# Start-up fills of the second phase (layers 2 and 3), with the engine hand-offs that follow them

A Trainium2 kernel in raw Bass, reviewed for correctness before it was run.

## The reference

~~~python
import numpy as np
import jax
import jax.numpy as jnp
def _softmax(x, axis=-1):
    return jax.nn.softmax(x, axis=axis)
def _gelu(x):
    return jax.nn.gelu(x, approximate=True)
def _silu(x):
    return jax.nn.silu(x)
def _sigmoid(x):
    return jax.nn.sigmoid(x)
def _layernorm(x, axis=-1, eps=1e-5):
    m = jnp.mean(x, axis=axis, keepdims=True)
    v = jnp.var(x, axis=axis, keepdims=True)
    return (x - m) / jnp.sqrt(v + eps)
def _scatter_add(tgt, idx, src, axis=0):
    return tgt.at[idx].add(src)
def _segment_sum(src, seg, n):
    return jax.ops.segment_sum(src, seg, n)
kernel_name = 'mk_conv_preact_d4_conv_nchw16_832dc0'
def setup_inputs(seed: int = 0):
    np.random.seed(seed)
    _w = jnp.asarray
    def _rec_inputs():
        import jax
        import jax.numpy as jnp
        _gk = jax.random.key(seed)
        x = -7.109e-05 + 0.9999 * jax.random.normal(jax.random.fold_in(_gk, 1), (8, 16, 512, 512), jnp.float32)
        return x
    x = _rec_inputs()
    def _L0_conv_setup():
        import jax, jax.numpy as jnp
        import numpy as np
        OUT_CHANNELS = 16
        IN_CHANNELS = 16
        EPS = 1e-08
        NEG_SLOPE = 0.1
        key = jax.random.key(seed)
        k1, _ = jax.random.split(key)
        x = jax.random.normal(k1, (16, IN_CHANNELS, 512, 512), dtype=jnp.float32)
        pattern = jnp.array([0, 1, 0, 0, 1, 0, 0, 1, 0, 0, 1, 0, 0, 1, 0, 0], dtype=jnp.float32)
        w = pattern - 0.01
        b = jnp.zeros((1,), dtype=jnp.float32)
        return {'x': x, 'w': w, 'b': b}
    _L0_conv_all = _L0_conv_setup()
    _L0_conv_in = {k: v for k, v in _L0_conv_all.items() if k in ('w', 'b', )}
    del _L0_conv_all
    def _L1_conv_setup():
        import jax, jax.numpy as jnp
        import numpy as np
        from jax import lax
        K = 3
        P = 1
        _CONV_PAD = K - 1 - P
        def _rconv(a, w):
            return lax.conv_general_dilated(a, w, window_strides=(1, 1), padding=[(_CONV_PAD, _CONV_PAD), (_CONV_PAD, _CONV_PAD)], dimension_numbers=('NCHW', 'OIHW', 'NCHW'))
        key = jax.random.key(seed)
        k1, k2, k3, k4, k5 = jax.random.split(key, 5)
        N, C_IN, C_OUT, H, W = (8, 16, 16, 512, 512)
        x = jax.random.normal(k1, (N, C_IN, H, W), dtype=jnp.float32)
        scale = 1.0 / np.sqrt(C_IN * K * K)
        w_real = jax.random.normal(k2, (C_IN, C_OUT, K, K), dtype=jnp.float32) * scale
        w_imag = jax.random.normal(k3, (C_IN, C_OUT, K, K), dtype=jnp.float32) * scale
        b_real = jax.random.normal(k4, (C_OUT,), dtype=jnp.float32) * scale
        b_imag = jax.random.normal(k5, (C_OUT,), dtype=jnp.float32) * scale
        return {'x': x, 'w_real': w_real, 'w_imag': w_imag, 'b_real': b_real, 'b_imag': b_imag}
    _L1_conv_all = _L1_conv_setup()
    _L1_conv_in = {k: v for k, v in _L1_conv_all.items() if k in ('w_real', 'w_imag', 'b_real', 'b_imag', )}
    del _L1_conv_all
    def _L2_conv_setup():
        import jax, jax.numpy as jnp
        from jax import lax
        import numpy as np
        ACTBIT = 8
        B, CIN, COUT, H, W, K = (32, 16, 16, 256, 256, 3)
        key = jax.random.key(seed)
        k1, k2, k3, k4 = jax.random.split(key, 4)
        x = jax.random.normal(k1, (B, CIN, H, W), dtype=jnp.float32)
        weight_int8 = jnp.round(jnp.clip(jax.random.normal(k2, (COUT, CIN, K, K)) * 40.0, -127.0, 127.0)).astype(jnp.float32)
        delta = jax.random.randint(k3, (COUT,), -8, -4).astype(jnp.float32)
        scale_weight = jnp.exp2(delta).astype(jnp.float32)
        bias = jax.random.normal(k4, (COUT,), dtype=jnp.float32)
        return {'x': x, 'weight_int8': weight_int8, 'scale_weight': scale_weight, 'bias': bias}
    _L2_conv_all = _L2_conv_setup()
    _L2_conv_in = {k: v for k, v in _L2_conv_all.items() if k in ('weight_int8', 'scale_weight', 'bias', )}
    del _L2_conv_all
    def _L3_conv_setup():
        import jax, jax.numpy as jnp
        import numpy as np
        K_SIZE = 3
        PAD = K_SIZE // 2
        def _diag_L(n, k):
            half = k // 2
            d = np.zeros(n, dtype=np.float32)
            d[:half] = 1.0
            d[n - half:] = 1.0
            if 2 * half < k:
                d[half] = 1.0
            return d
        def _circular_pad(w, H, W, k, p):
            w = jnp.roll(jnp.pad(jnp.flip(w, -1), ((0, 0), (0, 0), (0, 0), (0, W - k))), -p, axis=-1)
            w = jnp.roll(jnp.pad(jnp.flip(w, -2), ((0, 0), (0, 0), (0, H - k), (0, 0))), -p, axis=-2)
            return w
        key = jax.random.key(seed)
        kx, kw = jax.random.split(key)
        x = jax.random.normal(kx, (16, 16, 256, 256), dtype=jnp.float32)
        weight = jax.random.normal(kw, (16, 16, 3, 3), dtype=jnp.float32) * (2.0 / (16 * 9)) ** 0.5
        return {'x': x, 'weight': weight}
    _L3_conv_all = _L3_conv_setup()
    _L3_conv_in = {k: v for k, v in _L3_conv_all.items() if k in ('weight', )}
    del _L3_conv_all
    return {
        "x": x,
        "L0_conv_w": _L0_conv_in["w"],
        "L0_conv_b": _L0_conv_in["b"],
        "L1_conv_w_real": _L1_conv_in["w_real"],
        "L1_conv_w_imag": _L1_conv_in["w_imag"],
        "L1_conv_b_real": _L1_conv_in["b_real"],
        "L1_conv_b_imag": _L1_conv_in["b_imag"],
        "L2_conv_weight_int8": _L2_conv_in["weight_int8"],
        "L2_conv_scale_weight": _L2_conv_in["scale_weight"],
        "L2_conv_bias": _L2_conv_in["bias"],
        "L3_conv_weight": _L3_conv_in["weight"],
    }
def reference(x, L0_conv_w, L0_conv_b, L1_conv_w_real, L1_conv_w_imag, L1_conv_b_real, L1_conv_b_imag, L2_conv_weight_int8, L2_conv_scale_weight, L2_conv_bias, L3_conv_weight):
    import jax
    import jax.numpy as jnp
    def _L0_conv_ref(x, w, b):
        import jax, jax.numpy as jnp
        import numpy as np
        OUT_CHANNELS = 16
        IN_CHANNELS = 16
        EPS = 1e-08
        NEG_SLOPE = 0.1
        W2 = jnp.stack([jnp.roll(w, o) for o in range(OUT_CHANNELS)])
        y = jnp.einsum('bchw,oc->bohw', x, W2) + b[0]
        y = jnp.where(y >= 0, y, NEG_SLOPE * y)
        mn = jnp.min(y, axis=(2, 3), keepdims=True)
        mx = jnp.max(y, axis=(2, 3), keepdims=True)
        return (y - mn) / (mx - mn + EPS)
    def _L1_conv_ref(x, w_real, w_imag, b_real, b_imag):
        import jax, jax.numpy as jnp
        import numpy as np
        from jax import lax
        K = 3
        P = 1
        _CONV_PAD = K - 1 - P
        def _rconv(a, w):
            return lax.conv_general_dilated(a, w, window_strides=(1, 1), padding=[(_CONV_PAD, _CONV_PAD), (_CONV_PAD, _CONV_PAD)], dimension_numbers=('NCHW', 'OIHW', 'NCHW'))
        X = jnp.fft.rfftn(x, axes=(-2, -1), norm='backward')
        Xr, Xi = (jnp.real(X), jnp.imag(X))
        wr = jnp.transpose(jnp.flip(w_real, axis=(-2, -1)), (1, 0, 2, 3))
        wi = jnp.transpose(jnp.flip(w_imag, axis=(-2, -1)), (1, 0, 2, 3))
        Yr = _rconv(Xr, wr) - _rconv(Xi, wi) + b_real[:, None, None]
        Yi = _rconv(Xr, wi) + _rconv(Xi, wr) + b_imag[:, None, None]
        Y = lax.complex(Yr, Yi)
        return jnp.fft.irfftn(Y, axes=(-2, -1), norm='backward')
    def _L2_conv_ref(x, weight_int8, scale_weight, bias):
        import jax, jax.numpy as jnp
        from jax import lax
        import numpy as np
        ACTBIT = 8
        B, CIN, COUT, H, W, K = (32, 16, 16, 256, 256, 3)
        n = 2.0 ** (ACTBIT - 1) - 1.0
        x_cl = jnp.transpose(x, (0, 2, 3, 1))
        scale_input = jnp.max(jnp.abs(x_cl)) / 2.0 ** (ACTBIT - 1)
        x_q = jnp.round(jnp.clip(x_cl / scale_input, -n, n))
        w_hwio = jnp.transpose(weight_int8, (2, 3, 1, 0))
        acc = lax.conv_general_dilated(x_q, w_hwio, window_strides=(1, 1), padding=((1, 1), (1, 1)), dimension_numbers=('NHWC', 'HWIO', 'NHWC'))
        out = acc * (scale_input * scale_weight) + bias
        return jnp.transpose(out, (0, 3, 1, 2))
    def _L3_conv_ref(x, weight):
        import jax, jax.numpy as jnp
        import numpy as np
        K_SIZE = 3
        PAD = K_SIZE // 2
        def _diag_L(n, k):
            half = k // 2
            d = np.zeros(n, dtype=np.float32)
            d[:half] = 1.0
            d[n - half:] = 1.0
            if 2 * half < k:
                d[half] = 1.0
            return d
        def _circular_pad(w, H, W, k, p):
            w = jnp.roll(jnp.pad(jnp.flip(w, -1), ((0, 0), (0, 0), (0, 0), (0, W - k))), -p, axis=-1)
            w = jnp.roll(jnp.pad(jnp.flip(w, -2), ((0, 0), (0, 0), (0, H - k), (0, 0))), -p, axis=-2)
            return w
        B, Ci, H, W = x.shape
        k, p = (K_SIZE, PAD)
        w_pad = _circular_pad(weight, H, W, k, p)
        dL = jnp.asarray(np.outer(_diag_L(H, k), _diag_L(W, k)))
        Lw = jnp.fft.fft2(w_pad * dL)
        Kx = jnp.fft.ifft2(x, norm='ortho')
        z = jnp.einsum('oihw,bihw->bohw', Lw, Kx)
        y = jnp.fft.fft2(z, norm='ortho')
        return jnp.real(y).astype(x.dtype)
    def _gn(v, G=8, eps=1e-5):
        B_, C_, H_, W_ = v.shape
        g = v.reshape(B_, G, C_ // G, H_, W_)
        m = jnp.mean(g, axis=(2, 3, 4), keepdims=True)
        s = jnp.var(g, axis=(2, 3, 4), keepdims=True)
        return ((g - m) / jnp.sqrt(s + eps)).reshape(v.shape)
    def _ln_c(v, eps=1e-6):
        m = jnp.mean(v, axis=1, keepdims=True)
        s = jnp.var(v, axis=1, keepdims=True)
        return (v - m) / jnp.sqrt(s + eps)
    def _ln_t(v, eps=1e-5):
        m = jnp.mean(v, axis=-1, keepdims=True)
        s = jnp.var(v, axis=-1, keepdims=True)
        return (v - m) / jnp.sqrt(s + eps)
    def _to_tokens(v):
        B_, C_, H_, W_ = v.shape
        return v.reshape(B_, C_, H_ * W_).transpose(0, 2, 1)
    def _from_tokens(t, like):
        B_, C_, H_, W_ = like.shape
        return t.transpose(0, 2, 1).reshape(B_, C_, H_, W_)
    x = x + _L0_conv_ref(_gn(x), L0_conv_w, L0_conv_b)
    x = x + _L1_conv_ref(_gn(x), L1_conv_w_real, L1_conv_w_imag, L1_conv_b_real, L1_conv_b_imag)
    x = x + _L2_conv_ref(_gn(x), L2_conv_weight_int8, L2_conv_scale_weight, L2_conv_bias)
    x = x + _L3_conv_ref(_gn(x), L3_conv_weight)
    return x
_drawn_inputs = setup_inputs
def setup_inputs(seed=0):
    import zlib
    import numpy as np
    out = dict(_drawn_inputs(seed))
    spreads = {}
    factors = {'L1_conv_b_real': 186.525, 'L1_conv_b_imag': 200.0}
    for name, (base, spread) in spreads.items():
        noise = np.random.default_rng([zlib.crc32(name.encode()), seed]).standard_normal(out[name].shape)
        drawn = base * np.exp(spread * noise) if base else spread * noise
        out[name] = jnp.asarray(drawn.astype(out[name].dtype))
    for name, factor in factors.items():
        out[name] = (out[name] * factor).astype(out[name].dtype)
    return out
~~~

## The kernel before

This version failed with a data race:

~~~text
RaceCondition: Serialization hazard (Pool instruction with Q7 core 6 writing SBUF partitions 96-111 then Pool instruction with Q7 core 0 writing SBUF partitions 96-111): the earlier instruction is Pool instruction #2692 and engine Pool is only synchronized with Pool instructions through #2688 when the current instruction issues; two Q7 cores both reading, or both writing, the same 16 SBUF partitions at the same time can corrupt data and hang the Pool engine (seen on trn2 hardware). Make the Pool engine wait for the earlier instruction's completion before it issues the current one.
Earlier instruction:
I-5856 :  PL Memset out=[dt.float16@one_h_set:[[1, 128], [1, 1]]] mode=Const constant=15360  update:S[pads2_ready]++1
Current instruction:
I-5857 :  PL Memset out=[dt.float16@xhalo_set+394752:[[4112, 2], [1, 4112]]] mode=Const constant=20480  update:S[pads2_ready]++1
~~~

Parts that the change does not touch are left out, as marked.

~~~python
import concourse.bass as bass
from concourse import mybir
from contextlib import ExitStack
import numpy as np
C, H, W = 16, 512, 512
BANDS = 8
J = H // BANDS
P = 128
ITEMS = J + 1
HALF = W // 2
NE = HALF // 2 + 1
NO = HALF // 2
XH = NO + NE + 1
HB = BANDS // 2
HP = P // 2
GB = 3 * HP
GW = 2 * 3 * GB
X_SCALE = 32.0
F_SCALE = 64.0
G_SCALE = 8.0
XH_SCALE = 1.0 / G_SCALE
Y_SCALE = 1.0
I_SCALE = 2.0 ** 14
EDGE_G = 2.0
EDGE_XH_SCALE = 2.0 ** -8
EDGE_Y_SCALE = EDGE_XH_SCALE * EDGE_G * G_SCALE
R_SCALE = 0.125
W_SCALE = 256.0
MAGIC = 1.5 * 2.0 ** 23
# ... lines 30 to 99 left out
def program(nc, x, w0, b0, w1r, w1i, b1r, b1i, w2, sw2, b2, w3, out):
    f32, f16 = mybir.dt.float32, mybir.dt.float16
    ALU = mybir.AluOpType
    ACT = mybir.ActivationFunctionType
    AX = mybir.AxisListType.X
    B = x.shape[0]
    consts = {k: nc.inline_tensor(v, name="c_" + k).ap() for k, v in tables().items()}
    gscr = nc.dram_tensor("row_weights", (ITEMS, P, GW), f16, kind="Internal").ap()
    x2s = nc.dram_tensor("after_layer1", (B, H, C, W), f32, kind="Internal").ap()
    ctx = ExitStack()
    with ctx:
        def sb(name, shape, dt=f32, c=ctx):
            return c.enter_context(nc.sbuf_tensor(name, shape, dt))
        def ps(name, shape, c=ctx):
            return c.enter_context(nc.psum_tensor(name, shape, f32))
        def sem(name, c=ctx):
            return c.enter_context(nc.semaphore(name))
        X = sb("X", [P, J, 2, HALF])
# ... lines 118 to 130 left out
        with ExitStack() as p1:
# ... lines 132 to 153 left out
            with ExitStack() as p0:
# ... lines 155 to 189 left out
                def spread_lo(k, t):
                    return nc.gpsimd.tensor_tensor(
                        gbuf[:, k, t, 3 * GB:GW].rearrange("p (x s o) -> p x s o", s=HB, o=C),
                        comph[:, k, 1, t].rearrange("p (x o) -> p x o", o=C).unsqueeze(2).broadcast_to([P, 9, HB, C]),
# ... lines 194 to 196 left out
                with nc.Block() as block:
# ... lines 198 to 229 left out
                    def _(dve):
# ... lines 231 to 294 left out
                        links[0] = c0 + 10 * (J // 4)
                    @block.gpsimd
                    def _(pool):
                        pool.wait_ge(masks_ready, 1)
# ... lines 299 to 304 left out
            with ExitStack() as pm:
# ... lines 306 to 371 left out
                tile_stats = s_("tile_stats")
                pads_ready = s_("pads_ready")
                SMALL = 6
                Z_CREDIT = 4
                NEXT = 10
                AHEAD = J + 6 - NEXT
                block = pm.enter_context(nc.Block())
                @block.sync
                def _(sp):
# ... lines 381 to 425 left out
                    sp.wait_ge(loaded, (B + 1) * J * 16)
                @block.gpsimd
                def _(pool):
                    nc.gpsimd.memset(sumw[:, :, :, :], 0.0).then_inc(pads_ready, 1)
                    nc.gpsimd.memset(xh[:, :, :, :, :], 0.0).then_inc(pads_ready, 1)
                    pool.wait_ge(pads_ready, 2)
                    for k in range(2):
                        m = nc.gpsimd.tensor_tensor(sumw[:, k, 4], chanmask[:, :], trig[:, 0, 0:1].broadcast_to([P, C]), ALU.mult)
                    m.then_inc(pads_ready, 1)
                    def root(b, n):
                        pool.wait_ge(var_ready, b * 3 + n + 1)
                        nc.gpsimd.tensor_tensor(rstd[:, :], var[:, 1:2], half_pow[:, :], ALU.pow).then_inc(rstd_done, 1)
                    def sum_weights(b, j, k, first):
                        if not first:
                            pool.wait_ge(sum_done, b * J + j - 1)
                        nc.gpsimd.tensor_tensor(sumw[:, k, 0:3],
                                                chanmask[:, :].unsqueeze(1).broadcast_to([P, 3, C]),
                                                trig[:, j].unsqueeze(2).broadcast_to([P, 3, C]), ALU.mult).then_inc(sumw_ready, 1)
                    def folded(b, i, k):
                        pool.wait_ge(xn_ready, b * ITEMS + i + 1)
                        nc.gpsimd.tensor_tensor(fold[:, k, 0:HALF], xn[:, k, 0:HALF], xn[:, k, HALF:W], ALU.add)
                        nc.gpsimd.tensor_tensor(fold[:, k, HALF:W], xn[:, k, 0:HALF], xn[:, k, HALF:W],
                                                ALU.subtract).then_inc(fold_ready, 1)
                    def odd_part(b, i, k):
                        j = i - 1
                        pool.wait_ge(z_free, b * ITEMS + i + 1)
                        nc.gpsimd.tensor_tensor(X[:, j, 0], X[:, j, 0], zo[:, k], ALU.add)
                        nc.gpsimd.tensor_tensor(X[:, j, 1], X[:, j, 1], zo[:, k], ALU.subtract).then_inc(x2_ready, 1)
                    with pool.Fori(0, B) as b:
                        root(b, 0)
# ... lines 456 to 471 left out
                def _(act):
# ... lines 473 to 503 left out
                    def step(b, i, k4, on):
# ... lines 505 to 512 left out
                        if on(1):
                            act.wait_ge(f_done, b * ITEMS + i)
                            scale = (EDGE_XH_SCALE / F_SCALE if isinstance(i, int) and i == 1
                                     else XH_SCALE / (X_SCALE * F_SCALE))
                            nc.scalar.activation(xh[:, o, 0, :, 1:XH], pF[:, :, 0:XH - 1], ACT.Copy, scale=scale).then_inc(xh_hi, 1)
                        if on(5) and not (isinstance(i, int) and i == 5):
                            squares2(b, i - 6, k4)
                        if on(2):
                            act.wait_ge(yt_done, b * ITEMS + i - 1)
                            nc.scalar.activation(yt[:, k, 0].rearrange("p (n h m) -> p n h m", h=2, m=HP),
                                                 pY[:, :, 0:HALF].rearrange("p h (n m) -> p n h m", m=HP),
                                                 ACT.Copy).then_inc(yt_hi, 1)
                    act.wait_ge(pads_ready, 3)
                    act.sem_inc(sq_done, 4)
                    act.sem_inc(sq2_done, 4)
# ... lines 528 to 552 left out
                def _(pe):
# ... lines 554 to 646 left out
                    def i_group(i, k4):
                        g = groups["g"]
                        return g if k4 >= 2 else g - 1
                    pe.wait_ge(pads_ready, 3)
                    with pe.Fori(0, B) as b:
                        small(b, 0, pS[:, 0:2], gmean1[:, :], mv[:, :])
# ... lines 653 to 680 left out
                def _(dve):
# ... lines 682 to 720 left out
                    def step(link, b, i, k, on, more_stats):
# ... lines 722 to 733 left out
                        if on(1):
                            dve.wait_ge(xh_hi, q + i)
                            scale = (EDGE_XH_SCALE / F_SCALE if isinstance(i, int) and i == 1
                                     else XH_SCALE / (X_SCALE * F_SCALE))
                            nc.vector.scalar_tensor_tensor(out=xh[:, o, 1, :, 1:XH], in0=pF[:, :, 0:XH - 1], scalar=scale,
                                                           in1=xh[:, o, 0, :, 1:XH], op0=ALU.mult,
# ... lines 740 to 749 left out
                    N_IMAGE = 52
                    dve.wait_ge(pads_ready, 3)
                    dve.wait_ge(loaded, J * 16)
                    for j in range(AHEAD):
                        nc.vector.bn_stats(stats_x[:, j], Xf[:, j])
                    with dve.Fori(0, B) as b:
# ... lines 756 to 824 left out
                        link(nc.vector.tensor_tensor(rm[:, :], rstd[:, :], gm[:, 0:1], ALU.mult))
                        link(nc.vector.tensor_scalar(rs1[:, :], rstd[:, :], X_SCALE, None, ALU.mult))
                        link(nc.vector.tensor_scalar(bs1[:, :], rm[:, :], -X_SCALE, None, ALU.mult))
                        link(nc.vector.scalar_tensor_tensor(out=bse[:, :], in0=rm[:, :], scalar=-float(H), in1=plain_slot[:, :],
                                                            op0=ALU.mult, op1=ALU.mult))
# ... lines 830 to 859 left out
        RING = 8
        DELAY = 12
        HALO3 = 6 * C + 2
        PADS2 = 5
        with ExitStack() as p2:
# ... lines 865 to 870 left out
            taps3 = sb("taps3", [P, 3, 2, P], f16, p2)
            halo3 = sb("halo3", [HALO3, 3, P], f16, p2)
            bias2 = sb("bias2", [P, 1], f32, p2)
            wscale2 = sb("wscale2", [P, 1], f32, p2)
# ... lines 875 to 882 left out
            with ExitStack() as p0:
# ... lines 884 to 888 left out
                hs2 = sb("hs2", [96, P], f32, p0)
                hs3 = sb("hs3", [HALO3, 3, P], f32, p0)
                hs3h = sb("hs3h", [HALO3, 3, P], f16, p0)
                hi_rows = sb("hi_rows", [HALO3, 2], f32, p0)
                in_ = sem("setup2_in", p0)
                zeroed = sem("zeroed", p0)
                to_pe = sem("setup2_to_pe", p0)
                from_pe = sem("setup2_from_pe", p0)
                with nc.Block() as block:
                    @block.sync
                    def _(sp):
# ... lines 900 to 916 left out
                        for d in range(3):
                            load(hs3[0:3 * C, d, 0:C], w3[:, d, 0].unsqueeze(1).broadcast_to([C, 3, C]))
                            load(hs3[3 * C:6 * C, d, P - C:P], w3[:, d, 2].unsqueeze(1).broadcast_to([C, 3, C]))
                        load(hs3[6 * C:HALO3, 1], b2.rearrange("(a n) -> a n", a=1).unsqueeze(1).broadcast_to([2, BANDS, C]))
                        sp.wait_ge(in_, n)
                        sp.sem_inc(in_, 1)
# ... lines 923 to 977 left out
            with ExitStack() as pm:
# ... lines 979 to 988 left out
                xs = sb("xs3", [P, 3, RING, W + 2], f16, pm)
                xhalo = sb("xhalo", [HALO3, RING, W + 2], f16, pm)
                wrap = sb("wrap", [3 * C, W + 2], f16, pm)
                result = sb("result", [P, 4, W], f32, pm)
                mv = sb("mv2", [P, 2], f32, pm)
                gm = sb("gm2", [P, 2], f32, pm)
                var = sb("var2", [P, 2], f32, pm)
                rstd = sb("rstd2", [P, 1], f32, pm)
                rs3 = sb("rs3", [P, 1], f32, pm)
                bs3 = sb("bs3", [P, 1], f32, pm)
                pC2 = ps("pC2", [P, 4, W], pm)
                pC3 = ps("pC3", [P, 2, W], pm)
                def s_(n):
                    return sem(n, pm)
                pads_ready = s_("pads2_ready")
                scaled_ready, clipped, q_ready, conv2_done, x3_ready, sq3_done = (
                    s_("scaled_ready"), s_("clipped"), s_("q_ready"), s_("conv2_done"), s_("x3_ready"), s_("sq3_done"))
                qhalo_in = [s_(f"qhalo_in{k}") for k in range(4)]
                stats_in, stats_out, var_ready, rstd_done, norm3_ready = (
                    s_("stats2_in"), s_("stats2_out"), s_("var2_ready"), s_("rstd2_done"), s_("norm3_ready"))
                xn_ready, pads3_ready, hi_ready, lo_ready, dup_ready, conv3_done, x4_ready = (
                    s_("xn3_ready"), s_("pads3_ready"), s_("hi3_ready"), s_("lo3_ready"), s_("dup3_ready"), s_("conv3_done"), s_("x4_ready"))
                xhalo_in = [s_(f"xhalo_in{k}") for k in range(4)]
                wrap_in = s_("wrap_in")
                out_stored = [s_(f"out_stored{k}") for k in range(4)]
                loaded2 = [s_(f"loaded2_{k}") for k in range(2)]
                CONV2_CREDIT = RING - 1
                OUT_SCALE3 = 1.0 / (X_SCALE * W_SCALE)
                TURNS = DELAY + J + 7
                def live(n, lo, hi):
                    return not isinstance(n, int) or lo <= n < hi
                def turns(engine, step, first):
                    for t in range(first, 24):
                        step(t, t % RING, t // RING)
                    with engine.Fori(3, J // RING) as g:
                        for k in range(RING):
                            step(g * RING + k, k, g)
                    for t in range(J, TURNS):
                        step(t, t % RING, t // RING)
                block = pm.enter_context(nc.Block())
                @block.sync
                def _(sp):
                    for k in range(4):
                        sp.sem_inc(out_stored[k], 16)
                    def taps(rows, n):
                        return bass.AP(tensor=rows.tensor, offset=rows.offset, ap=[[RING * (W + 2), C], [1, 3], [1, n]])
                    def two(t, slot, n):
                        return t[:, slot:slot + 2].rearrange("p s w -> p (s w)")[:, 0:n]
                    def halos2(b, u, k):
                        w = u - 1
                        here, past = (k + 4) % RING, (k + 2) % RING
                        if live(u, 0, J):
                            sp.wait_ge(q_ready, b * J + u + 1)
                        if isinstance(u, int) and u == 0:
                            sp.dma_start(qhalo[0:3 * C, 0, 0:W], zero[:, :]).then_inc(qhalo_in[0], 16)
                            sp.dma_start(qhalo[0:3 * C, 1, 0:W], taps(q[P - C:P, 1, 0:W], W)).then_inc(qhalo_in[0], 16)
                        elif isinstance(u, int) and u == J:
                            sp.dma_start(qhalo[3 * C:6 * C, RING - 2, 0:W], taps(q[0:C, 0, 0:W], W)).then_inc(qhalo_in[3], 16)
                            sp.dma_start(qhalo[3 * C:6 * C, RING - 1, 0:W], zero[:, :]).then_inc(qhalo_in[3], 16)
                        else:
                            sp.dma_start(two(qhalo[3 * C:6 * C], past, 2 * W + 2), taps(q[0:C, here, 0:W], 2 * W + 2)).then_inc(qhalo_in[past // 2], 16)
                            sp.dma_start(two(qhalo[0:3 * C], here, 2 * W + 2), taps(q[P - C:P, here, 0:W], 2 * W + 2)).then_inc(qhalo_in[here // 2], 16)
                    def rows(p0, slot):
                        return xs[p0:p0 + C, :, slot:slot + 2].rearrange("c h s w -> c h (s w)")
                    def halos3(b, t, k):
                        src = (k - 1) % RING
                        sp.wait_ge(lo_ready, b * ITEMS + t)
                        sp.wait_ge(dup_ready, b * ITEMS + t)
                        if isinstance(t, int) and t == 1:
                            sp.dma_start(xhalo[0:3 * C, 1], xs[P - C:P, :, 1]).then_inc(xhalo_in[0], 16)
                            return
                        past = (k - 3) % RING
                        sp.dma_start(two(xhalo[3 * C:6 * C], past, 2 * W + 4), rows(0, src)).then_inc(xhalo_in[past // 2], 16)
                        if isinstance(t, int) and t == 3:
                            sp.dma_start(wrap[:, :], xs[0:C, :, 2]).then_inc(wrap_in, 16)
                        if isinstance(t, int) and t == J + 1:
                            sp.dma_start(xhalo[0:3 * C, 0], xs[P - C:P, :, 0]).then_inc(xhalo_in[0], 16)
                            sp.wait_ge(wrap_in, (b + 1) * 16)
                            sp.dma_start(xhalo[3 * C:6 * C, 0], wrap[:, :]).then_inc(xhalo_in[0], 16)
                        else:
                            sp.dma_start(two(xhalo[0:3 * C], src, 2 * W + 4), rows(P - C, src)).then_inc(xhalo_in[src // 2], 16)
                    def store(b, v, k):
                        tile, slot = v - 1, (k - 9) % 4
                        sp.wait_ge(x4_ready, b * J + v)
                        sp.dma_start(out[b].rearrange("c (j s) w -> j s c w", s=BANDS)[tile], result[:, slot]).then_inc(out_stored[slot], 16)
                    def load(b, w, k, g):
                        slot = (k - 10) % 4 // 2
                        sp.wait_ge(x4_ready, (b - 1) * J + w + 2)
                        sp.wait_ge(loaded2[slot], (b * (J // 4) + 2 * g - 3 + (k + 2) // 4) * 16)
                        sp.dma_start(Xf[:, bass.ds(w, 2)],
                                     x2s[b].rearrange("(j s) c w -> (s c) j w", s=BANDS)[:, bass.ds(w, 2)]).then_inc(loaded2[slot], 16)
                    for k in range(2):
                        sp.sem_inc(loaded2[k], 16 * (J // 4))
                    def both(b, c3, c2):
                        def step(t, k, g):
                            if c3 and c2 and k % 2 == 0 and live(t, 10, J + 10):
                                load(b + 1, t - 10, k, g)
                            if c2 and k % 2 == 0 and live(t, DELAY, DELAY + J + 1):
                                halos2(b + 1, t - DELAY, k)
                            if c3 and k % 2 == 1 and live(t, 1, J + 2):
                                halos3(b, t, k)
                            if c3 and live(t, 9, J + 9):
                                store(b, t - 8, k)
                        return step
                    turns(sp, both(-1, False, True), DELAY)
                    if B > 1:
                        with sp.Fori(0, B - 1) as b:
                            turns(sp, both(b, True, True), 0)
                    turns(sp, both(B - 1, True, False), 0)
                    for k in range(4):
                        sp.wait_ge(out_stored[k], (B * (J // 4) + 1) * 16)
                @block.gpsimd
                def _(pool):
                    nc.gpsimd.memset(q[:, :, :], 0.0).then_inc(pads_ready, 1)
                    nc.gpsimd.memset(zero[:, :], 0.0).then_inc(pads_ready, 1)
                    nc.gpsimd.memset(one_col[:, :], 1.0).then_inc(pads_ready, 1)
                    nc.gpsimd.memset(one_h[:, :], 1.0).then_inc(pads_ready, 1)
                    nc.gpsimd.memset(xhalo[6 * C:HALO3], X_SCALE).then_inc(pads_ready, 1)
                    pool.wait_ge(pads_ready, PADS2)
                    def circular(b, i, k):
                        pool.wait_ge(xn_ready, b * ITEMS + i + 1)
                        nc.gpsimd.tensor_tensor(xn[:, k, 0:1], xn[:, k, W:W + 1], one_col[:, :], ALU.mult)
                        nc.gpsimd.tensor_tensor(xn[:, k, W + 1:W + 2], xn[:, k, 1:2], one_col[:, :],
                                                ALU.mult).then_inc(pads3_ready, 1)
                    def double(b, i, slot):
                        pool.wait_ge(hi_ready, b * ITEMS + i + 1)
                        nc.gpsimd.tensor_tensor(xs[:, 2, slot], xs[:, 0, slot], one_h[:, :].broadcast_to([P, W + 2]),
                                                ALU.mult).then_inc(dup_ready, 1)
                    with pool.Fori(0, B) as b:
                        pool.wait_ge(var_ready, b + 1)
                        nc.gpsimd.tensor_tensor(rstd[:, :], var[:, 1:2], half_pow[:, :], ALU.pow).then_inc(rstd_done, 1)
                        circular(b, 0, 0)
                        with pool.Fori(0, J // RING) as g:
                            for k in range(RING):
                                double(b, g * RING + k, (k + 1) % RING)
                                circular(b, g * RING + k + 1, (k + 1) % 2)
                        double(b, J, 1)
                @block.scalar
                def _(act):
                    def scale2(b, w, k, g):
                        if k % 2 == 0:
                            act.wait_ge(loaded2[k % 4 // 2], (b * (J // 4) + 2 * g - 3 + k // 4 + 1) * 16)
                        if not (isinstance(w, int) and w < 4):
                            wait_alone(act, q_ready, b * J + w - 3, passed)
                        nc.scalar.activation(scaled[:, k % 4], Xf[:, w], ACT.Identity, bias=qbias[:, bass.ds(b, 1)],
                                             scale=qscale[:, bass.ds(b, 1)]).then_inc(scaled_ready, 1)
                    def square3(b, j, k):
                        act.wait_ge(sq3_done, b * J + j + 1)
                        act.wait_ge(x3_ready, b * J + j + 1)
                        nc.scalar.activation(unused[:, k % 2], Xf[:, j], ACT.Square, bias=bias2[:, :],
                                             accum_out=sq3[:, bass.ds(j, 1)]).then_inc(sq3_done, 1)
                    def normal(b, i, k):
                        if not (isinstance(i, int) and i < 2):
                            wait_alone(act, lo_ready, b * ITEMS + i - 1, passed)
                        tile = J - 1 if isinstance(i, int) and i == 0 else i - 1
                        nc.scalar.activation(xn[:, k % 2, 1:W + 1], Xf[:, tile], ACT.Identity, bias=bs3[:, :],
                                             scale=rs3[:, :]).then_inc(xn_ready, 1)
                    def high(b, i, k):
                        act.wait_ge(pads3_ready, b * ITEMS + i + 1)
                        if not (isinstance(i, int) and i < RING):
                            act.wait_ge(conv3_done, b * J + i - (RING - 1))
                        nc.scalar.activation(xs[:, 0, k], xn[:, (k - 1) % 2], ACT.Copy).then_inc(hi_ready, 1)
                    def both(b, c3, c2):
                        def step(t, k, g):
                            u = t - DELAY
                            if c2 and live(u, 0, J):
                                scale2(b + 1, u, k, g)
                            if c3 and live(t, 1, ITEMS + 1):
                                high(b, t - 1, k)
                            if c3 and live(t, 0, ITEMS):
                                normal(b, t, k)
                            if c2 and live(u, 7, J + 7):
                                square3(b + 1, u - 7, k)
                        return step
                    act.wait_ge(pads_ready, PADS2)
                    act.sem_inc(sq3_done, 2)
                    turns(act, both(-1, False, True), DELAY)
                    if B > 1:
                        with act.Fori(0, B - 1) as b:
                            act.wait_ge(norm3_ready, b + 1)
                            turns(act, both(b, True, True), 0)
                    act.wait_ge(norm3_ready, B)
                    turns(act, both(B - 1, True, False), 0)
                @block.tensor
                def _(pe):
                    pe.sem_inc(conv2_done, CONV2_CREDIT)
                    def conv2(b, w, k, g):
                        slot = (k - 1) % RING
                        m = slot // 2
                        fixed = 16 if m == 0 or isinstance(w, int) and w >= J - 2 else 0
                        done = w // RING if isinstance(w, int) else g - 3 + (k + 7) // 8
                        pe.wait_ge(qhalo_in[m], b * (32 * (J // RING) + (16 if m in (0, 3) else 0)) + 32 * (done + 1) + fixed)
                        pe.wait_ge(q_ready, b * J + w + 1)
                        if not (isinstance(w, int) and w < 4):
                            pe.wait_ge(x3_ready, b * J + w - 3)
                        for d in range(3):
                            nc.tensor.matmul(pC2[:, slot % 4], taps2[:, d], q[:, k, d:d + W], start=d == 0, stop=False)
                        nc.tensor.matmul(pC2[:, slot % 4], halo2[:, :], qhalo[:, slot, 0:W], start=False, stop=True).then_inc(conv2_done, 1)
                    def conv3(b, v, k, g):
                        slot, own, bank = (k + 2) % RING, (k + 3) % RING, pC3[:, k % 2]
                        m = slot // 2
                        done = v // RING if isinstance(v, int) else g + (k - 6) // 8
                        pe.wait_ge(xhalo_in[m], 32 * (b * (9 if m == 0 else 8) + done + 1))
                        pe.wait_ge(lo_ready, b * ITEMS + v + 1)
                        if not (isinstance(v, int) and v < 3):
                            pe.wait_ge(x4_ready, b * J + v - 2)
                        for d in range(3):
                            for n, (wh, h) in enumerate(((0, 0), (0, 1), (1, 0))):
                                nc.tensor.matmul(bank, taps3[:, d, wh], xs[:, h, own, d:d + W], start=d == 0 and n == 0, stop=False)
                        for d in range(3):
                            mm = nc.tensor.matmul(bank, halo3[:, d], xhalo[:, slot, d:d + W], start=False, stop=d == 2)
                        mm.then_inc(conv3_done, 1)
                    def stats(b):
                        pe.wait_ge(stats_in, b + 1)
                        nc.tensor.matmul(pS[:, 0:2], gmean2[:, :], mv[:, :], start=True, stop=True).then_inc(stats_out, 1)
                    def both(b, c3, c2):
                        def step(t, k, g):
                            w, v = t - DELAY - 5, t - 6
                            if c2 and live(w, 0, J):
                                conv2(b + 1, w, k, g)
                            if c3 and live(v, 1, J + 1):
                                conv3(b, v, k, g)
                        return step
                    pe.wait_ge(pads_ready, PADS2)
                    turns(pe, both(-1, False, True), DELAY)
                    stats(0)
                    if B > 1:
                        with pe.Fori(0, B - 1) as b:
                            turns(pe, both(b, True, True), 0)
                            stats(b + 1)
                    turns(pe, both(B - 1, True, False), 0)
                @block.vector
                def _(dve):
                    N_IMAGE = 7
                    def clip(b, w, k):
                        dve.wait_ge(scaled_ready, b * J + w + 1)
                        nc.vector.tensor_scalar(scaled[:, k % 4], scaled[:, k % 4], 127.0, -127.0, ALU.min, ALU.max).then_inc(clipped, 1)
                    def quant(b, w, k):
                        dve.wait_ge(clipped, b * J + w + 1)
                        dve.wait_ge(conv2_done, b * J + w + 1)
                        nc.vector.tensor_scalar(q[:, (k + 5) % RING, 1:W + 1], scaled[:, k % 4], MAGIC, -MAGIC, ALU.add,
                                                ALU.add).then_inc(q_ready, 1)
                    def update(b, w, k):
                        dve.wait_ge(conv2_done, b * J + w + 1 + CONV2_CREDIT)
                        nc.vector.scalar_tensor_tensor(out=Xf[:, w], in0=pC2[:, (k - 2) % 4], scalar=oscale2[:, :], in1=Xf[:, w],
                                                       op0=ALU.mult, op1=ALU.add,
                                                       accum_out=sum3[:, bass.ds(w, 1)]).then_inc(x3_ready, 1)
                    def low(b, i, k):
                        dve.wait_ge(hi_ready, b * ITEMS + i + 1)
                        nc.vector.tensor_tensor(xs[:, 1, k], xn[:, (k - 1) % 2], xs[:, 0, k], ALU.subtract).then_inc(lo_ready, 1)
                    def finish(b, v, k, g):
                        tile, slot = v - 1, k % 4
                        dve.wait_ge(conv3_done, b * J + v)
                        n = tile // 4 if isinstance(tile, int) else 2 * g - 2 + k // 4
                        dve.wait_ge(out_stored[slot], (b * (J // 4) + n + 1) * 16)
                        nc.vector.scalar_tensor_tensor(out=result[:, slot], in0=pC3[:, (k - 1) % 2], scalar=OUT_SCALE3,
                                                       in1=Xf[:, tile], op0=ALU.mult, op1=ALU.add).then_inc(x4_ready, 1)
                    def both(b, c3, c2):
                        def step(t, k, g):
                            u, v = t - DELAY, t - 7
                            if c3 and live(v, 1, J + 1):
                                finish(b, v, k, g)
                            if c2 and live(u, 6, J + 6):
                                update(b + 1, u - 6, k)
                            if c2 and live(u, 0, J):
                                clip(b + 1, u, k)
                            if c3 and live(t, 1, ITEMS + 1):
                                low(b, t - 1, k)
                            if c2 and live(u, 0, J):
                                quant(b + 1, u, k)
                        return step
                    def stats(b):
                        link = Chain(links[0] + b * N_IMAGE)
                        wait_alone(dve, x3_ready, (b + 1) * J, passed)
                        link(nc.vector.tensor_reduce(mv[:, 0:1], sum3[:, :], AX, ALU.add))
                        wait_alone(dve, sq3_done, (b + 1) * J + 2, passed)
                        link(nc.vector.tensor_reduce(mv[:, 1:2], sq3[:, :], AX, ALU.add))
                        link(nc.vector.scalar_tensor_tensor(out=mv[:, 0:1], in0=mv[:, 0:1], scalar=1.0 / (J * W), in1=bias2[:, :],
                                                            op0=ALU.mult, op1=ALU.add))
                        nc.vector.tensor_scalar(mv[:, 1:2], mv[:, 1:2], 1.0 / (J * W), None, ALU.mult).then_inc(stats_in, 1)
                        dve.wait_ge(stats_out, b + 1)
                        link(nc.vector.tensor_copy(gm[:, :], pS[:, 0:2]))
                        link(nc.vector.scalar_tensor_tensor(out=var[:, 0:1], in0=gm[:, 0:1], scalar=gm[:, 0:1], in1=gm[:, 1:2],
                                                            op0=ALU.mult, op1=ALU.subtract))
                        nc.vector.tensor_scalar(var[:, 1:2], var[:, 0:1], -1.0, 1e-5, ALU.mult, ALU.add).then_inc(var_ready, 1)
                        nc.vector.tensor_tensor(gm[:, 0:1], gm[:, 0:1], bias2[:, :], ALU.subtract)
                        dve.wait_ge(rstd_done, b + 1)
                        link(nc.vector.tensor_scalar(rs3[:, :], rstd[:, :], X_SCALE, None, ALU.mult))
                        link(nc.vector.scalar_tensor_tensor(out=bs3[:, :], in0=rs3[:, :], scalar=-1.0, in1=gm[:, 0:1],
                                                            op0=ALU.mult, op1=ALU.mult))
                        dve.sem_inc(norm3_ready, 1)
                        assert link.n == N_IMAGE, link.n
                    dve.wait_ge(pads_ready, PADS2)
                    turns(dve, both(-1, False, True), DELAY)
                    stats(0)
                    if B > 1:
                        with dve.Fori(0, B - 1) as b:
                            turns(dve, both(b, True, True), 0)
                            stats(b + 1)
                    turns(dve, both(B - 1, True, False), 0)
_INS = ["x", "w0", "b0", "w1r", "w1i", "b1r", "b1i", "w2", "sw2", "b2", "w3"]
def layouts(i):
    def spectrum(w):
        return np.ascontiguousarray(np.transpose(w, (0, 2, 3, 1))[:, ::-1, ::-1]).reshape(C, 144)
    w = np.asarray(i["L0_conv_w"])
    return {
        "x": np.asarray(i["x"]),
        "w0": np.ascontiguousarray(np.stack([np.roll(w, o) for o in range(C)]).T),
        "b0": np.asarray(i["L0_conv_b"]),
        "w1r": spectrum(np.asarray(i["L1_conv_w_real"])),
        "w1i": spectrum(np.asarray(i["L1_conv_w_imag"])),
        "b1r": np.asarray(i["L1_conv_b_real"]),
        "b1i": np.asarray(i["L1_conv_b_imag"]),
        "w2": np.ascontiguousarray(np.transpose(np.asarray(i["L2_conv_weight_int8"]), (1, 3, 2, 0))),
        "sw2": np.asarray(i["L2_conv_scale_weight"]),
        "b2": np.asarray(i["L2_conv_bias"]),
        "w3": np.ascontiguousarray(np.transpose(np.asarray(i["L3_conv_weight"]), (1, 3, 2, 0))[:, ::-1, ::-1]),
    }
def kernel(**inputs):
    import concourse.bacc as _bacc
    from concourse import mybir as _mybir
    from concourse.bass_utils import run_bass_kernel_spmd as _run
    nc = _bacc.Bacc("TRN2", target_bir_lowering=False, num_devices=1)
    arrays, args = {}, []
    given = layouts(inputs)
    for name in _INS:
        a = np.ascontiguousarray(given[name])
        arrays[f"in_{name}_dram"] = a
        args.append(nc.dram_tensor(f"in_{name}_dram", a.shape, _mybir.dt.from_np(a.dtype), kind="ExternalInput").ap())
    o = nc.dram_tensor("out_0_dram", given["x"].shape, _mybir.dt.float32, kind="ExternalOutput").ap()
    program(nc, *args, o)
    r = _run(nc, [arrays], core_ids=[0])
    return r.results[0]["out_0_dram"]
~~~

## The change

The second phase runs the quantised convolution and the circular convolution over ring buffers, with neighbour rows passed by DMA into `qhalo` and `xhalo`. Rows 96 and 97 of `xhalo` hold the constant `X_SCALE`, so that the layer 2 bias enters through the halo matmul. That constant fill moves from the Pool engine to the Vector engine, which ends the overlap of two Q7 cores on partitions 96-111. The fill still increments `pads_ready`, so Pool, Scalar, Tensor and Vector go on waiting for `PADS2` = 5.

~~~diff
--- before.py
+++ after.py
@@ -1102,9 +1102,8 @@
                     nc.gpsimd.memset(q[:, :, :], 0.0).then_inc(pads_ready, 1)
                     nc.gpsimd.memset(zero[:, :], 0.0).then_inc(pads_ready, 1)
                     nc.gpsimd.memset(one_col[:, :], 1.0).then_inc(pads_ready, 1)
                     nc.gpsimd.memset(one_h[:, :], 1.0).then_inc(pads_ready, 1)
-                    nc.gpsimd.memset(xhalo[6 * C:HALO3], X_SCALE).then_inc(pads_ready, 1)
                     pool.wait_ge(pads_ready, PADS2)
                     def circular(b, i, k):
                         pool.wait_ge(xn_ready, b * ITEMS + i + 1)
                         nc.gpsimd.tensor_tensor(xn[:, k, 0:1], xn[:, k, W:W + 1], one_col[:, :], ALU.mult)
@@ -1277,8 +1276,9 @@
                         link(nc.vector.scalar_tensor_tensor(out=bs3[:, :], in0=rs3[:, :], scalar=-1.0, in1=gm[:, 0:1],
                                                             op0=ALU.mult, op1=ALU.mult))
                         dve.sem_inc(norm3_ready, 1)
                         assert link.n == N_IMAGE, link.n
+                    nc.vector.memset(xhalo[6 * C:HALO3], X_SCALE).then_inc(pads_ready, 1)
                     dve.wait_ge(pads_ready, PADS2)
                     turns(dve, both(-1, False, True), DELAY)
                     stats(0)
                     if B > 1:
~~~

## The check

The check is the build for the chip, then a run in the instruction-level simulator with its race detector on. The run must end, and the outputs must be finite and agree with the reference within bounds. The ways it can end:

A. it passes
B. a data race: two accesses to the same memory (SBUF, PSUM or DRAM) that nothing orders, a PSUM bank conflict among them
C. a semaphore race: a wait that different increments can meet, or an increment or clear that is not ordered with a wait and can change what the wait sees
D. deadlock or hang: instructions wait on each other for ever, whether the build finds the cycle, the simulator stops, or the run times out
E. NaN or inf turns up in an output or on the way
F. wrong values: finite, but they differ from the reference by more than the check allows
G. a read of memory that was never written or still holds another tile's data, or an access out of bounds
H. the build refuses the kernel: no space, an operand or instruction that the hardware rules do not allow, or a check of the builder such as low-precision accumulation
I. the chip stops the program with an error

## The review, before the run

**The moved fill.** Pool now issues four fills and Vector one, each adding 1 to `pads_ready`. Pool, Scalar, Tensor and Vector all wait for 5, the full total, so no subset of increments can satisfy a wait. Vector issues its memset before its own wait, so there is no cycle.

Rows 96:98 are disjoint from the DMA writes to `xhalo[0:3 * C]` and `xhalo[3 * C:6 * C]`. Tensor reads them only after `pe.wait_ge(pads_ready, PADS2)`. The remaining Pool fills start at partition 0, so each core stays on its own partitions and the reported hazard is gone. An fp16 memset on two partitions from 96 is an ordinary Vector operand.

**Layer 2 ring, image 0 (`both(-1, False, True)`), safe parts.**
- `quant` writes tile w into `q` slot (w+1)%8. It waits for `conv2_done` ≥ w+1 with 7 credits, so tile w-7 has been convolved and the old tile w-8 is free.
- `qhalo_in[0]` receives 32 at u=0 and 16 at u=2, and `conv2` waits for 48. Each image adds 272 to `qhalo_in[0]` and `qhalo_in[3]` and 256 to the other two, which matches the formula.
- `scaled` has four slots, guarded by `q_ready` ≥ w-3. The `pC2` banks are guarded by `x3_ready` ≥ w-3.
- `loaded2` starts with 16 loads of credit per slot. `2 * g - 3 + k // 4` equals w//4 for w = t-12.
- Fills and `quant` cover the full `q` rows that the taps read, so nothing unwritten is read.

**Layer 2 halos at the end of the image.** This is the least trusted place. `both` on the sync engine calls `halos2` only for even k, so u takes the values 0, 2, …, 62, 64. The guard is `if live(u, 0, J): sp.wait_ge(q_ready, b * J + u + 1)`.

At u=62 (t=74) it waits for 63, which covers tiles 0 to 62. That is enough for its own sources, slots 6 and 7, which hold tiles 61 and 62.

At u=64 (t=76), `live(64, 0, 64)` is false, so no wait is emitted. The branch `elif isinstance(u, int) and u == J` then issues `taps(q[0:C, 0, 0:W], W)`. Slot 0 is tile 63, since `quant` at t=75 has k=3 and (3+5)%8 = 0. Reading it needs `q_ready` ≥ 64.

Nothing else supplies that order. At t=75 k is odd and c3 is off, so sync does nothing. In the first pass sync has no stores, loads or layer 3 halos. The last value it has seen is 63, and Vector still has `update`, `clip` and `quant` of tile 63 to run. A step for u=63 would have waited for 64, but the pairing skips it.

The DMA read of `q[0:16, 0]` and Vector's write of tile 63 are therefore unordered. If the read comes early, it takes tile 55's row as the bottom halo of tile 62. The later passes have the same gap, because their layer 3 waits say nothing about tile 63 of the image in layer 2.

The write side of this DMA is safe. `q_ready` ≥ 63 implies that tiles up to 55 are convolved, so `qhalo` slots 6 and 7 are free.

**Second doubt, later in time.** The DMA into `wrap` reads `xs` slot 2 at t=3, and `wrap_in` is waited on only at t=65. Item 9 rewrites that slot at t=10. Tensor waits for a later DMA of the same queue, which is only indirect evidence that the `wrap` read has ended. The DMA page of the Trainium skill (DMA: Bandwidth & Descriptors) names the completion semaphore as the ordering an author has.

**Layer 3 otherwise.** `halos3` at t=65 waits for all 65 items. Slot arithmetic for `xs`, `xn` and `xhalo` agrees across engines. No cycle of waits and no numeric change was found.

Chances: A 7%, B 85%, C 2%, D 1%, E 1%, F 2%, G 1%, H 1%, I 0%.

Forecast: B.

## The result

The version failed with a data race.

~~~text
RaceCondition: Single-core race (core 0)
READ(q) without proper synchronization with prior op WRITE(q) which is DVE instruction #6829, but this READ is only synchronized with DVE instructions through #6826. The current op is SDMA packets on HWDGE queue of SP (qSPDynamicHW) engines 0,1,2,3,4,5,6,7,8,9,10,11,12,13,14,15 (#2200 on engine 0).
Prior Instruction I-9833 : DVE TensorScalarPtr wait:S[conv2_done]>=64 out=[dt.float16@q_set+1:[[4112, 128], [1, 512]]] in=[dt.float32@scaled_set+1536:[[2048, 128], [1, 512]], 12582912, -12582912] op0=AluOpType.add reverse0=False op1=AluOpType.add reverse1=False apply_transpose=False is_tensor_scalar_addr=False is_scalar_tensor_tensor=False is_tensor_tensor_scan=False negate_second_output=False  update:S[q_ready]++1
Current Instruction I-4896 :  SP DMACopy out=[dt.float16@qhalo_set+200460:[[4112, 48], [1, 1], [1, 512]]] in=[dt.float16@q_set:[[4112, 16], [1, 3], [1, 512]]] queue=qSPDynamicHW mode=Copy oob_is_err=True cce_op=AluOpType.bypass single_packet=False ant_dge_precooked=False  update:S[qhalo_in3]+=16
~~~

## The repair

A later version passed the same check. Against the failing version:

~~~diff
--- before.py
+++ after.py
@@ -1031,20 +1031,19 @@
                     for k in range(4):
                         sp.sem_inc(out_stored[k], 16)
                     def taps(rows, n):
                         return bass.AP(tensor=rows.tensor, offset=rows.offset, ap=[[RING * (W + 2), C], [1, 3], [1, n]])
                     def two(t, slot, n):
                         return t[:, slot:slot + 2].rearrange("p s w -> p (s w)")[:, 0:n]
                     def halos2(b, u, k):
                         w = u - 1
                         here, past = (k + 4) % RING, (k + 2) % RING
-                        if live(u, 0, J):
-                            sp.wait_ge(q_ready, b * J + u + 1)
+                        sp.wait_ge(q_ready, b * J + (J if isinstance(u, int) and u == J else u + 1))
                         if isinstance(u, int) and u == 0:
                             sp.dma_start(qhalo[0:3 * C, 0, 0:W], zero[:, :]).then_inc(qhalo_in[0], 16)
                             sp.dma_start(qhalo[0:3 * C, 1, 0:W], taps(q[P - C:P, 1, 0:W], W)).then_inc(qhalo_in[0], 16)
                         elif isinstance(u, int) and u == J:
                             sp.dma_start(qhalo[3 * C:6 * C, RING - 2, 0:W], taps(q[0:C, 0, 0:W], W)).then_inc(qhalo_in[3], 16)
                             sp.dma_start(qhalo[3 * C:6 * C, RING - 1, 0:W], zero[:, :]).then_inc(qhalo_in[3], 16)
                         else:
                             sp.dma_start(two(qhalo[3 * C:6 * C], past, 2 * W + 2), taps(q[0:C, here, 0:W], 2 * W + 2)).then_inc(qhalo_in[past // 2], 16)
                             sp.dma_start(two(qhalo[0:3 * C], here, 2 * W + 2), taps(q[P - C:P, here, 0:W], 2 * W + 2)).then_inc(qhalo_in[here // 2], 16)
~~~

## Why

**The fault.** On the sync engine, `halos2` is called only for even `k`, under `live(t, DELAY, DELAY + J + 1)`, so u runs 0, 2, …, 62, 64. Its only wait on the quantised tiles is guarded:

`if live(u, 0, J):`
`sp.wait_ge(q_ready, b * J + u + 1)`

For u = J = 64 the guard is false and no wait is emitted. The next branch still copies `taps(q[0:C, 0, 0:W], W)`, the bottom neighbour row for tile 62.

**Counting the message out.**
- `quant` of tile 63 runs at t = 75, where k = 3. It reads `scaled` slot 3, which is 3 × 512 = 1536, and writes `q` slot (3 + 5) % 8 = 0 from column 1. It waits for `conv2_done` ≥ 64, so the image is 0. The tool prints the matching offsets and wait: `scaled_set+1536`, `q_set+1`, `wait:S[conv2_done]>=64`.
- The current DMA writes `qhalo_set+200460`. That is 48 × 4112 + 6 × 514, or row 48, slot 6 (`RING - 2`). It reads `q_set` from offset 0 and adds to `qhalo_in3`. This is the first copy of the u = J branch.
- The last `q_ready` value that sync waited for is 63, at u = 62 (t = 74). `quant` of tile 62 supplies it. In this pass Vector then issues `update` of tile 57 and `clip` and `quant` of tile 63. Three instructions after #6826 is #6829, as in the message, provided the numbering skips separate waits, which the text does not state.

At t = 75 the sync engine does nothing, because k is odd and c3 is off. Nothing orders the read after the write.

**Relation to the change.** The moved memset has no part in this. The earlier Pool hazard is not what this run reports. The `halos2` lines were already in the earlier version, whose run ended on the Pool hazard.

**The repair.** The one line that replaces the guard and its wait is the cure:

`sp.wait_ge(q_ready, b * J + (J if isinstance(u, int) and u == J else u + 1))`

At u = 64 sync now waits for b·64 + 64. Only `quant` increments `q_ready`, on the writing instruction itself, so that value means tile 63 is written. This is a real order, not a way to quiet the check. For every other u the wait is the same as before.

The cap at J matters. A plain `u + 1` would wait for 65, the next image's first tile. The tile 62 matmul needs this DMA's `qhalo_in[3]` increments, and Vector's `stats` needs all 64 `x3_ready`, so that form would hang (reasoned, not run).

**What is not settled.** The tool names one pair in image 0. The second copy of the branch, from `zero`, was never at risk from this write. The same gap in later images follows from the code, since sync has no layer 3 work left at t = 75 and 76, but no run shows it separately. The repaired version passed over all images.

## On a chip

It could do harm on a chip: the engines run independently and synchronise only through semaphores (the Trainium skill, "Trainium Architecture — The Big Picture"), so the DMA may read slot 0 before or during Vector's write. The bottom halo of tile 62 would then hold some or all of tile 55's quantised row, giving wrong values with no error. This rests on that page and the code; how often the DMA would win is not shown.

## The review in hindsight

The review named the fault, the letter and the mechanism. The deciding step was to evaluate the guard at the last trip: "At u=64 (t=76), `live(64, 0, 64)` is false, so no wait is emitted." It then identified slot 0 as tile 63 by counting `k`, and looked for any other order on the sync engine before concluding there was none. The tool's slots, wait value and semaphore agree with its numbers.

It also kept the changed line apart from the fault, closing the five `pads_ready` increments first and then tracing code that the change did not touch.

One smaller point did not materialise. The "Second doubt" about `wrap` and `xs` slot 2 was not reported here, and the repaired version passed, with no change to those lines in its diff. The review presented it as secondary, and the letter did not depend on it.

## What to carry to other kernels

When a wait sits behind a range guard, evaluate the guard at the first and last trip and compare it with the accesses made on that trip: here the final copy ran one step past the range that guarded its wait. When steps are issued in pairs, check that the trip which would have carried the last wait is not the one skipped. After a change that clears one race, trace the rest of the program as well, since a run that stops at the first report does not show the races that come after it. An edge wait must cover the access made on that trip; check also that its producer can reach the awaited value before it needs the consumer.
